# A change to a kernel

A Trainium2 kernel in raw Bass. Each change is traced through the code before it is run; then its result is given, and at the end why.

## The inputs

From the reference program:

~~~python
kernel_name = 'mk_decoder_preln_d1_seqx_r8_062bf8'
~~~

The reference program's inputs, by name, type and shape:

~~~text
x: float32 [32, 128, 128]
ctx_2048: float32 [32, 128, 256]
mask_BxS2_fk1: float32 [32, 128]
L0_attn_w_qs: float32 [128, 1024]
L0_attn_w_ks: float32 [128, 1024]
L0_attn_w_vs: float32 [128, 1024]
L0_attn_w_rel_pos_k: float32 [192, 1024]
L0_attn_rel_embed_bias: float32 [1, 8, 1, 128]
L0_attn_rel_pos_bias: float32 [1, 8, 1, 128]
L0_attn_w_out: float32 [1024, 128]
L0_attn_b_out: float32 [128]
L0_xattn_W_src: float32 [256, 256]
L0_xattn_b_src: float32 [256]
L0_xattn_W_tgt: float32 [128, 128]
L0_xattn_b_tgt: float32 [128]
L0_xattn_W_out: float32 [128, 256]
L0_xattn_b_out: float32 [128]
L0_ffn_Wqkv: float32 [6, 128, 3072]
L0_ffn_q_scale: float32 [6, 64]
L0_ffn_k_scale: float32 [6, 64]
L0_ffn_Wo: float32 [6, 1024, 128]
L0_ffn_ln_g: float32 [6, 128]
L0_ffn_ln_b: float32 [6, 128]
L0_ffn_W1: float32 [6, 128, 682]
L0_ffn_b1: float32 [6, 682]
L0_ffn_W2: float32 [6, 341, 128]
L0_ffn_b2: float32 [6, 128]
~~~

## The kernel

This version passes the check below. Parts that the changes do not touch are left out, as marked.

~~~python
import math
import numpy as np
import concourse.bass as bass
import concourse.mybir as mybir
from concourse.alu_op_type import AluOpType as ALU
from contextlib import ExitStack
F32 = mybir.dt.float32
BF16 = mybir.dt.bfloat16
F32R = mybir.dt.float32r
ACT = mybir.ActivationFunctionType
X_AXIS = mybir.AxisListType.X
B, T, D = 32, 128, 128
# ... lines 13 to 17 left out
LAYERS, HL, DL = 6, 16, 64
# ... lines 19 to 21 left out
G = 4
UNITS = B * HL // G
QUAD = 4
QUADS = B // QUAD
NQ = QUAD * T
FF_CHUNKS = [(0, 128), (128, 128), (256, FF - 256)]
OUT_CHUNKS = INNER // 128
EPS = 1e-5
# ... lines 30 to 33 left out
def positional_features():
# ... lines 35 to 43 left out
    mean = np.linspace(T / n, float(T), n, dtype=f)[None, :]
    conc = (mean / f(stddev)) ** 2
    rate = mean / f(stddev ** 2)
# ... lines 47 to 69 left out
    k = f(1.0) / scale
    return np.ascontiguousarray(np.stack([cos * q, cos * k, sin * q * sign, sin * k * sign], 1).astype(f))
def band_mask():
    i, j = np.arange(T)[:, None], np.arange(T)[None, :]
    return np.where((j <= i) & (j >= i - WINDOW), 0.0, MASKED).astype(np.float32)
def head_rows():
    return (np.arange(D)[:, None] // DX == np.arange(HX)[None, :]).astype(np.float32)
CONSTANTS = {
# ... lines 78 to 86 stand in the diff
        for k in range(period):
            emit(k, i, lambda d: True)
    for i in range(bodies - peeled_last, bodies):
        for k in range(period):
# ... lines 91 to 96 stand in the diff
          W_src, b_src, W_tgt, b_tgt, W_outx, b_outx,
          Wqkv, q_scale, k_scale, Wo, ln_g, ln_b, W1, b1, W2, b2,
          pos_feats, rotary, band, head_rows_in, eye, out):
    ctx = ExitStack()
    with ctx:
        def sb(name, shape, dt=F32):
            return ctx.enter_context(nc.sbuf_tensor(name, shape, dt))
# ... lines 104 to 107 left out
        ident = sb("ident", [128, 128])
# ... lines 109 to 111 left out
        mean_w = sb("mean_w", [128, 128])
        neg_half = sb("neg_half", [128, 2 * G])
        x_all = sb("x_all", [128, B, D])
        zT = sb("zT", [128, B, T])
# ... lines 116 to 121 left out
        own_crossed = sb("own_crossed", [128, 2, 4, 2 * G, DL])
        own = own_crossed[:, 0]
        crossed = own_crossed[:, 1]
        wqkv_raw = own_crossed[:, :, :, :, :].rearrange("p a b h n -> p (a b h n)")[:, 0:3 * INNER]
# ... lines 126 to 138 left out
        def wait_apart(eng, semaphore, value):
            eng.wait_ge(semaphore, value)
            eng.sem_inc(passed[id(eng)], 1)
# ... lines 142 to 158 left out
        mrow = sb1("mrow", [128, B, T])
        mcol = sb1("mcol", [128, B])
# ... lines 161 to 176 left out
        mask_raw = sbs("mask_raw", [B, T])
# ... lines 178 to 180 left out
        W0_LOADS = [
# ... lines 182 to 196 left out
            (ident[:, :], eye), (band_f[:, :], band),
        ]
        def setup_tensor(pe):
# ... lines 200 to 209 left out
            for h in range(H0):
                bank = banks[n[0] % 2]
                group(*[(bank[:, 128 * j:128 * j + 128], w[:, h * DK:(h + 1) * DK], ident[:, :], True, True, True)
# ... lines 213 to 226 left out
            group(*[(bank[:, (2 * c + o) * 128:(2 * c + o) * 128 + 128], src_raw[:, o, c * 128:(c + 1) * 128],
                     ident[:, :], True, True, True) for c in range(2) for o in range(2)])
            bank = banks[n[0] % 2]
            group((bank[:, 0:128], tgt_raw[:, :], ident[:, :], True, True, True),
                  (bank[:, 128:256], outx_raw[:, 0:128], ident[:, :], True, True, True),
                  (bank[:, 256:384], outx_raw[:, 128:256], ident[:, :], True, True, True),
                  (bank[:, 384:384 + B], mask_raw[:, :], ident[0:B, 0:B], True, True, True))
        def setup_vector(dve):
# ... lines 235 to 242 left out
            nc.vector.tensor_copy(ident_bf[:, :], ident[:, :]).then_inc(const_cast, 1)
            nc.vector.tensor_copy(band_bf[:, :, :], band_f[:, :].unsqueeze(1).to_broadcast([128, 2, T])).then_inc(const_cast, 1)
            for h in range(H0):
# ... lines 246 to 251 left out
                nc.vector.tensor_copy(pb_rep[:, :], pbias[:, h:h + 1].to_broadcast([128, 128])).then_inc(setup_cp, 1)
                bank = banks[n[0] % 2]
                take(lambda: nc.vector.tensor_scalar(A_w[:, h, :], bank[:, 0:128], SCORE_SCALE0, None, ALU.mult),
# ... lines 255 to 257 left out
                take(lambda: nc.vector.tensor_scalar(C_w[:, h, :], bank[:, 0:NR], SCORE_SCALE0, None, ALU.mult),
# ... lines 259 to 262 left out
            take(lambda: nc.vector.tensor_copy(tgtT[:, :], bank[:, 0:128]),
                 lambda: nc.vector.tensor_copy(outxT[:, :, :], bank[:, 128:384].rearrange("p (c n) -> p c n", c=2)),
                 lambda: nc.vector.tensor_copy(mcol[:, :], bank[:, 384:384 + B]))
# ... lines 266 to 320 left out
        def part1_sync(sp):
            def emit(k, i, on):
# ... lines 323 to 337 left out
            pipeline(sp, B, 2, 0, emit, peeled=2)
# ... lines 339 to 341 left out
        def part1_tensor(pe):
            def emit(k, i, on):
# ... lines 344 to 346 left out
                if on(0):
# ... lines 348 to 352 left out
                    nc.tensor.transpose(SMALL_T, xh[:, i0, :], ident[:, :]).then_inc(S1["xhT_mm"], 1)
                if on(1):
# ... lines 355 to 359 left out
                    for c in range(2):
                        last = nc.tensor.transpose(CTX_T[:, c * 128:c * 128 + 128], ctx_sb[:, i1, c * 128:c * 128 + 128], ident[:, :])
# ... lines 362 to 371 left out
                if on(3):
# ... lines 373 to 379 left out
                    nc.tensor.transpose(SMALL_T, zh[:, :], ident[:, :]).then_inc(S1["zT_mm"], 1)
# ... lines 381 to 400 left out
                if on(2):
                    pe.wait_ge(S1["exp2"], u2 + 1)
                    pe.wait_ge(S1["summed2"], u2 + 1)
                    for h in range(HX):
                        last = nc.tensor.transpose(W1b[h // HALF][:, h % HALF * 128:h % HALF * 128 + 128], p2[:, i2, h, :], ident[:, :])
# ... lines 406 to 411 left out
                if on(1):
# ... lines 413 to 415 left out
                    for h in range(H0):
                        last = nc.tensor.transpose(W1b[h // HALF][:, h % HALF * 128:h % HALF * 128 + 128], sc[:, i1, h, :], ident[:, :])
# ... lines 418 to 435 left out
                if on(2):
# ... lines 437 to 441 left out
                    nc.tensor.transpose(SMALL_T, upd[:, :], ident[:, :]).then_inc(S1["updT_mm"], 1)
# ... lines 443 to 449 left out
                if on(1):
# ... lines 451 to 454 left out
                    nc.tensor.transpose(SMALL_T, xh2[:, i1, :], ident[:, :]).then_inc(S1["xh2T_mm"], 1)
# ... lines 456 to 472 left out
            pipeline(pe, B, 2, 3, emit, peeled=2)
        def part1_scalar(act):
            def emit(k, i, on):
# ... lines 476 to 533 left out
            pipeline(act, B, 2, 3, emit, peeled=2)
        def part1_vector(dve):
            def batch(u):
                return bass.ds(u, 1)
            def norm_stats(src, st, mv, which, u):
                nc.vector.bn_stats(st, src).then_inc(S1["stats" + which], 1)
                wait_apart(dve, S1["stats" + which], u + 1)
                nc.vector.bn_aggr(mv, st).then_inc(S1["mean" + which], 1)
            def first_norm(u, j, again):
# ... lines 543 to 547 left out
                nc.vector.tensor_scalar(xh[:, j, :], xin, mv1[:, j, 0:1], rs1[:, j, :], ALU.subtract, ALU.mult).then_inc(S1["xh"], 1)
            def emit(k, i, on):
# ... lines 550 to 552 left out
                def pos_pair(pr):
                    dve.wait_ge(S1["pos_mm"], 4 * u0 + pr + 1)
                    nc.vector.tensor_tensor(pos_sb[:, 2 * pr:2 * pr + 2, :].rearrange("p h n -> p (h n)"), POS_PS[pr][:, 0:2 * NR],
                                            pos_c[:, 2 * pr:2 * pr + 2, :].rearrange("p h n -> p (h n)"), ALU.add).then_inc(S1["pos"], 1)
                def sum_scores(j):
                    part = sc[:, i0, HALF * j:HALF * (j + 1), :].rearrange("p h n -> p (h n)")
                    return nc.vector.tensor_tensor(part, W0[j][:, :], part, ALU.add)
                if on(2):
# ... lines 561 to 564 left out
                    for j in range(2):
                        last = nc.vector.tensor_tensor(p2[:, i2, HALF * j:HALF * (j + 1), :], W1b[j][:, :].rearrange("p (h n) -> p h n", h=HALF),
                                                       madd[:, :].unsqueeze(1).to_broadcast([128, HALF, T]), ALU.add)
# ... lines 568 to 573 left out
                    nc.vector.tensor_scalar(nmax2[:, i2, :], r2max[:, :], SCORE_SCALEX, None, ALU.mult).then_inc(S1["nmax2"], 1)
# ... lines 575 to 584 left out
                if on(0):
# ... lines 586 to 589 left out
                    for j in range(2):
                        last = nc.vector.tensor_tensor(GT[:, i0, HALF * j:HALF * (j + 1), :], W0[j][:, :].rearrange("p (h n) -> p h n", h=HALF),
                                                       u_b[:, HALF * j:HALF * (j + 1)].unsqueeze(2).to_broadcast([128, HALF, T]), ALU.add)
                    last.then_inc(S1["G"], 1)
                if on(1):
# ... lines 595 to 598 left out
                    nc.vector.scalar_tensor_tensor(kT[:, :], KQ_PS, bk[:, :], mr, ALU.add, ALU.mult).then_inc(S1["kv"], 1)
# ... lines 600 to 603 left out
                    nc.vector.tensor_tensor(vdst, V_PS.rearrange("p (h n) -> p h n", h=HX), bv_row[:, :].rearrange("p (h n) -> p h n", h=HX), ALU.add).then_inc(S1["v2b"], 1)
                    nc.vector.tensor_scalar(madd[:, :], mr, 0.0, MASKED, ALU.is_equal, ALU.mult).then_inc(S1["madd"], 1)
                    dve.wait_ge(S1["v2b"], u1 + 1)
                    nc.vector.tensor_scalar(vdst, vdst, mcol[:, batch(u1)], None, ALU.mult).then_inc(S1["v2"], 1)
                if on(-1):
                    first_norm(u0 + 1, (k + 1) % 2, reused(first, k, -1, 2))
                if on(2):
# ... lines 611 to 616 left out
                    nc.vector.tensor_tensor(upd[:, :].rearrange("p (h n) -> p h n", h=HX), o2[:, :, 0:DX],
                                            r2[:, :].unsqueeze(2).to_broadcast([128, HX, DX]), ALU.mult).then_inc(S1["upd"], 1)
                if on(1):
# ... lines 620 to 623 left out
                    nc.vector.tensor_tensor(x1[:, i1, :], O_PS, xb[:, i1, :], ALU.add).then_inc(S1["x1"], 1)
# ... lines 625 to 630 left out
                if on(1):
# ... lines 632 to 634 left out
                    nc.vector.tensor_scalar(xh2[:, i1, :], x1[:, i1, :], mv2[:, i1, 0:1], rs2[:, i1, :], ALU.subtract, ALU.mult).then_inc(S1["xh2"], 1)
                if on(0):
                    sum_scores(1).then_inc(S1["summed"], 1)
                if on(1):
# ... lines 639 to 641 left out
                    nc.vector.scalar_tensor_tensor(q2T[:, :], KQ_PS, btgt[:, :], mr, ALU.add, ALU.mult).then_inc(S1["q2T"], 1)
                if on(2):
# ... lines 644 to 646 left out
                    nc.vector.tensor_tensor(xout, O_PS, x1b[:, i2, :], ALU.add).then_inc(S1["x2"], 1)
# ... lines 648 to 652 left out
                if on(2):
# ... lines 654 to 656 left out
                    nc.vector.tensor_scalar(zh[:, :], xout, mv3[:, i2, 0:1], rs3[:, i2, :], ALU.subtract, ALU.mult).then_inc(S1["zh"], 1)
            first_norm(0, 0, False)
            pipeline(dve, B, 2, 2, emit, peeled=2, peeled_last=1)
        r2max = sb1("r2max", [128, HX])
        def part1_pool(pool):
            def rstd(mv, rs, which, u):
                wait_apart(pool, S1["mean" + which], u + 1)
                nc.gpsimd.tensor_scalar(rs, mv[:, 1:2], EPS, 0.0, ALU.add, ALU.add).then_inc(S1["shift" + which], 1)
                pool.wait_ge(S1["shift" + which], u + 1)
                nc.gpsimd.tensor_tensor(rs, rs, neg_half[:, 0:1], ALU.pow).then_inc(S1["rstd" + which], 1)
            def first_norm(u, j):
                rstd(mv1[:, j, :], rs1[:, j, :], "1", u)
            def emit(k, i, on):
# ... lines 670 to 672 left out
                if on(1):
                    pool.wait_ge(S1["rinv"], u1 + 1)
                    nc.gpsimd.tensor_tensor(sc[:, i1, :, :], sc[:, i1, :, :], rinv[:, i1, :].unsqueeze(2).to_broadcast([128, H0, T]), ALU.mult).then_inc(S1["pn"], 1)
                    nc.gpsimd.tensor_tensor(xb[:, i1, :], x_all[:, bass.ds(u1, 1), :].rearrange("p a n -> p (a n)"), bo0_row[:, :], ALU.add).then_inc(S1["xb"], 1)
# ... lines 677 to 679 left out
                    nc.gpsimd.tensor_tensor(kexp[:, :, :], kT[:, :].unsqueeze(1).to_broadcast([128, HX, T]),
                                            heads[:, :].unsqueeze(2).to_broadcast([128, HX, T]), ALU.mult).then_inc(S1["kexp"], 1)
                if on(-1):
                    first_norm(u0 + 1, (k + 1) % 2)
                if on(1):
                    rstd(mv2[:, i1, :], rs2[:, i1, :], "2", u1)
                    nc.gpsimd.tensor_tensor(x1b[:, i1, :], x1[:, i1, :], box_row[:, :], ALU.add).then_inc(S1["x1b"], 1)
                if on(2):
                    rstd(mv3[:, i2, :], rs3[:, i2, :], "3", u2)
            first_norm(0, 0)
            pipeline(pool, B, 2, 2, emit, peeled=2, peeled_last=1)
# ... lines 691 to 696 left out
        vecs = sb("vecs", [128, 3])
# ... lines 698 to 702 left out
        sq = sb("sq", [128, 2, 2 * G, DL])
# ... lines 704 to 716 left out
        xs4 = sb("xs4", [128, 2, QUAD, T])
        xc = sb("xc", [128, 2, NQ])
        xsq = sb("xsq", [128, 2, NQ])
        var_sb = sb("var_sb", [128, QUAD])
        rstd_rep = sb("rstd_rep", [128, QUAD, T])
        xn0 = sb("xn0", [128, NQ])
        xn_f = sb("xn_f", [128, NQ])
        xn_hi = sb("xn_hi", [128, 2, NQ], F32R)
        xn_lo = sb("xn_lo", [128, 2, NQ], F32R)
        xn = (xn_hi, xn_lo)
# ... lines 727 to 729 left out
        res = sb("res", [128, 2, QUAD, D])
        L = {n: sem("l_" + n) for n in (
            "w_attn w_ffn wqkv_hi wqkv_split w1_hi w1_split tab xs_hi xs proj_qk proj square ssum clamp rn own_crossed rot0 rot v T1 qkT S mx nm exp T2 pT PV ri o OT oT WO res").split()}
        Fm = {n: sem("f_" + n) for n in (
            "xs4 mean_mm xc sq var_mm var rstd rstd_rep rstd_mm xn0 xn_f xn_hi xn ga gelu u y_mm res").split()}
# ... lines 735 to 737 left out
        ATTN_LOADS, FFN_LOADS = 4, 10
# ... lines 739 to 743 left out
        def layer_loads(sp):
            def load_attention(l):
                if not isinstance(l, int):
                    wait_apart(sp, L["proj"], l * UNITS)
                    wait_apart(sp, L["rot0"], l * UNITS)
                    wait_apart(sp, L["tab"], l)
                    wait_apart(sp, L["WO"], l * B)
                lay = bass.ds(l, 1)
                sp.dma_start(wqkv_raw, Wqkv[lay].rearrange("a p n -> p (a n)")).then_inc(L["w_attn"], 16)
                sp.dma_start(wo[:, :, :], Wo[lay].rearrange("a (c p) n -> p (a c) n", p=128)).then_inc(L["w_attn"], 16)
                sp.dma_start(qk_scl[:, 0, :], q_scale[lay].rearrange("a n -> (a n)").partition_broadcast(128)).then_inc(L["w_attn"], 16)
                sp.dma_start(qk_scl[:, 1, :], k_scale[lay].rearrange("a n -> (a n)").partition_broadcast(128)).then_inc(L["w_attn"], 16)
            def load_ffn(l):
                lay = bass.ds(l, 1)
                if not isinstance(l, int):
                    wait_apart(sp, Fm["res"], l * QUADS)
                sp.dma_start(w1_raw[:, :], W1[lay].rearrange("a p n -> p (a n)")).then_inc(L["w_ffn"], 16)
                sp.dma_start(w2[:, 0:2, :], W2[lay, 0:256].rearrange("a (c p) n -> p (a c) n", p=128)).then_inc(L["w_ffn"], 16)
                sp.dma_start(w2[0:FF - 256, 2, :], W2[lay, 256:FF].rearrange("a p n -> p (a n)")).then_inc(L["w_ffn"], 16)
                for j, v in enumerate((ln_g, ln_b, b2)):
                    sp.dma_start(vecs[:, j:j + 1], v[lay].rearrange("a p -> p a")).then_inc(L["w_ffn"], 16)
                for half in range(2):
                    sp.dma_start(b1c[:, half, 0:2], b1[lay, half * FF:half * FF + 256].rearrange("a (c p) -> p (a c)", p=128)).then_inc(L["w_ffn"], 16)
                    sp.dma_start(b1c[0:FF - 256, half, 2:3], b1[lay, half * FF + 256:(half + 1) * FF].rearrange("a p -> p a")).then_inc(L["w_ffn"], 16)
            return load_attention, load_ffn
        def split_product(out_ap, lhsT, rhs):
# ... lines 770 to 776 stand in the diff
                def n(d):
                    return U + first + (k - d)
                if on(0):
                    bt = k // UB % 2
                    if k % UB == 0:
                        pe.wait_ge(L["xs"], NB + batch_of(i, k, 0) + 1)
                    if reused(first, k, 0, 2):
                        pe.wait_ge(L["own_crossed"], n(0) - 1)
# ... lines 785 to 787 left out
                if on(3):
# ... lines 789 to 791 left out
                    for c in range(4):
                        last = nc.tensor.transpose(qkT_ps[:, c * T:(c + 1) * T], rot[:, (k - 3) % 4, 2 * c:2 * c + 2, :].rearrange("p h n -> p (h n)"), ident[:, :])
                    last.then_inc(L["T1"], 1)
                if on(7):
# ... lines 796 to 798 left out
                    if on(9) and (k - 9) % UB == UB - 1:
                        pe.wait_ge(L["res"], NB + batch_of(i, k, 9) + 1)
                    for c in range(2):
                        last = nc.tensor.transpose(oT_ps[:, c * T:(c + 1) * T], o_sb[:, (k - 7) % 2, 2 * c:2 * c + 2, :].rearrange("p h n -> p (h n)"), ident[:, :])
# ... lines 803 to 820 left out
                if on(5):
# ... lines 822 to 824 left out
                    for h in range(G):
                        last = nc.tensor.transpose(pT_ps[:, h * T:(h + 1) * T], p[:, (k - 5) % 2, h, :], ident[:, :])
# ... lines 827 to 836 left out
                if on(8) and (k - 8) % UB == UB - 1:
                    pe.wait_ge(L["oT"], n(8) + 1)
                    if on(7):
                        pe.wait_ge(L["oT"], n(7) + 1)
                    for c in range(OUT_CHUNKS):
                        slot = (k - 8 - (UB - 1) + c // 2) % 8
                        last = nc.tensor.matmul(y_ps, wo[:, c, :], oT[:, slot, c % 2 * T:(c % 2 + 1) * T], start=(c == 0), stop=(c == OUT_CHUNKS - 1))
# ... lines 844 to 853 stand in the diff
                def n(d):
                    return U + first + (k - d)
                if on(3):
                    act.wait_ge(L["T1"], n(3) + 1)
                    if reused(first, k, 3, 2):
                        act.wait_ge(L["S"], n(3) - 1)
                    nc.scalar.activation(qkT[:, (k - 3) % 2, :, :].rearrange("p c n -> p (c n)"), qkT_ps[:, :], ACT.Copy).then_inc(L["qkT"], 1)
                if on(7):
                    act.wait_ge(L["OT"], n(7) + 1)
                    nc.scalar.activation(oT[:, (k - 7) % 8, :], oT_ps, ACT.Copy).then_inc(L["oT"], 1)
                if on(0):
                    act.wait_ge(L["proj_qk"], n(0) + 1)
                    if reused(first, k, 0, 2):
                        act.wait_ge(L["ssum"], n(0) - 1)
                    nc.scalar.activation(sq[:, k % 2, :, :].rearrange("p h n -> p (h n)"), banks[k % 2][:, :], ACT.Square).then_inc(L["square"], 1)
                if on(0):
                    act.wait_ge(L["proj"], n(0) + 1)
                    if reused(first, k, 0, 8):
                        act.wait_ge(L["PV"], n(0) - 7)
                    nc.scalar.activation(v_sb[:, k % 8, :, 0:DL], v_ps.rearrange("p (h n) -> p h n", h=G), ACT.Copy).then_inc(L["v"], 1)
                if on(4):
                    act.wait_ge(L["nm"], n(4) + 1)
                    if reused(first, k, 4, 2):
                        act.wait_ge(L["T2"], n(4) - 1)
                    for h in range(G):
# ... lines 879 to 889 stand in the diff
                hi, lo = (x[:, j, :] for x in xs)
                nc.vector.tensor_copy(hi[0:64, :], z[0:64, :])
                nc.vector.tensor_copy(hi[64:128, 1:T], z[64:128, 0:T - 1]).then_inc(L["xs_hi"], 1)
                dve.wait_ge(L["xs_hi"], NB + b + 1)
                nc.vector.tensor_tensor(lo[0:64, :], z[0:64, :], hi[0:64, :].bitcast(F32), ALU.subtract)
                nc.vector.tensor_tensor(lo[64:128, 1:T], z[64:128, 0:T - 1], hi[64:128, 1:T].bitcast(F32), ALU.subtract).then_inc(L["xs"], 1)
            def emit(k, i, on):
                first = 8 * i
                def n(d):
                    return U + first + (k - d)
                if on(1):
# ... lines 901 to 905 left out
                    nc.vector.tensor_tensor(own[:, j4, :, :].rearrange("p (a h) n -> p a h n", a=2), qk,
                                            rot_tab[:, 0:2, :].unsqueeze(2).to_broadcast([128, 2, G, DL]), ALU.mult)
                    nc.vector.tensor_tensor(crossed[:, j4, :, :].rearrange("p (a h) n -> p a h n", a=2), qk,
                                            rot_tab[:, 2:4, :].unsqueeze(2).to_broadcast([128, 2, G, DL]), ALU.mult).then_inc(L["own_crossed"], 1)
                    if reused(first, k, 1, 2):
                        dve.wait_ge(L["clamp"], n(1) - 1)
                    nc.vector.tensor_reduce(ss[:, j, :], sq[:, j, :, :], X_AXIS, ALU.add).then_inc(L["ssum"], 1)
                if on(4):
# ... lines 914 to 919 left out
                    nc.vector.tensor_tensor(nm[:, j, :, :], mx[:, j, :, :].rearrange("p o h -> p h o"),
                                            rn[:, (k - 4) % 8, 0:G].rearrange("p (h o) -> p h o", o=2), ALU.mult).then_inc(L["nm"], 1)
# ... lines 922 to 926 left out
                if on(6):
# ... lines 928 to 934 left out
                    nc.vector.tensor_tensor(o_sb[:, j, :, :], pv[:, :, 0:DL], ri[:, j, :].unsqueeze(2).to_broadcast([128, G, DL]), ALU.mult).then_inc(L["o"], 1)
                if on(8) and (k - 8) % UB == UB - 1:
# ... lines 937 to 939 left out
                    nc.vector.tensor_tensor(zb, y_ps, zb, ALU.add).then_inc(L["res"], 1)
                if on(-2) and (k + 2) % UB == 0:
                    if reused(first, k, -2, 2 * UB):
                        dve.wait_ge(L["proj"], n(-2) - UB)
                    shifted_batch(batch_of(i, k, -2), (k + 2) // UB % 2)
            dve.wait_ge(L["w_attn"], 16 * ATTN_LOADS * (l + 1))
            for a in range(2):
                last = nc.vector.tensor_tensor(rot_tab[:, 2 * a:2 * a + 2, :], rot_base[:, 2 * a:2 * a + 2, :], qk_scl[:, :, :], ALU.mult)
# ... lines 948 to 954 stand in the diff
                first = 8 * i
                def n(d):
                    return U + first + (k - d)
                j, j4 = k % 2, k % 4
                wait_apart(pool, L["ssum"], n(0) + 1)
                nc.gpsimd.tensor_scalar(ssc[:, j, :], ss[:, j, :], 1e-24, 0.0, ALU.max, ALU.add).then_inc(L["clamp"], 1)
                pool.wait_ge(L["clamp"], n(0) + 1)
                if reused(first, k, 0, 8):
                    pool.wait_ge(L["exp"], n(0) - 7)
                nc.gpsimd.tensor_tensor(rn[:, k % 8, :], ssc[:, j, :], neg_half[:, 0:2 * G], ALU.pow).then_inc(L["rn"], 1)
                pool.wait_ge(L["own_crossed"], n(0) + 1)
# ... lines 966 to 968 left out
                nc.gpsimd.tensor_tensor(rot[:, j4, :, 0:hl], own[:, j4, :, 0:hl], crossed[:, j4, :, hl:DL], ALU.add)
                nc.gpsimd.tensor_tensor(rot[:, j4, :, hl:DL], own[:, j4, :, hl:DL], crossed[:, j4, :, 0:hl], ALU.add).then_inc(L["rot0"], 1)
                pool.wait_ge(L["rn"], n(0) + 1)
                pool.wait_ge(L["rot0"], n(0) + 1)
                nc.gpsimd.tensor_tensor(rot[:, j4, G:2 * G, :], rot[:, j4, G:2 * G, :],
                                        rn[:, k % 8, G:2 * G].unsqueeze(2).to_broadcast([128, G, DL]), ALU.mult).then_inc(L["rot"], 1)
            pipeline(pool, UNITS, 8, 0, emit)
        mean_ps, var_ps, yf_ps = banks[0], banks[1], banks[7]
        def ffn_tensor(pe, l):
            Q = l * QUADS
            def emit(k, i, on):
                first = 2 * i
                def n(d):
                    return Q + first + (k - d)
                def gate_value(c):
                    turn = 3 * n(2) + c
                    g_ps, a_ps = gate_banks(c, k)
                    c0, m = FF_CHUNKS[c]
                    if not (isinstance(first, int) and 3 * (first + k - 2) + c < 2):
                        pe.wait_ge(Fm["u"], turn - 1)
                    xq = [x[:, k % 2, :] for x in xn]
# ... lines 990 to 1015 stand in the diff
                    pe.wait_ge(Fm["u"], 3 * n(3) + 3)
                    for c, (c0, m) in enumerate(FF_CHUNKS):
                        last = nc.tensor.matmul(yf_ps[:, :], w2[0:m, c, :], uf[0:m, (k - 3) % 2, c, :], start=(c == 0), stop=(c == 2))
# ... lines 1019 to 1027 stand in the diff
        def ffn_scalar(act, l):
            Q = l * QUADS
            def emit(k, i, on):
                first = 2 * i
# ... lines 1032 to 1041 stand in the diff
                        act.wait_ge(Fm["ga"], turn + 1)
                        g_ps, _ = gate_banks(c, k)
                        t = (3 * (k % 2) + c) % 2
# ... lines 1045 to 1052 stand in the diff
                first = 2 * i
# ... lines 1054 to 1081 stand in the diff
                    dve.wait_ge(Fm["y_mm"], n(3) + 1)
                    zb = zT[:, bass.ds((first + (k - 3)) * QUAD, QUAD), :].rearrange("p a n -> p (a n)")
# ... lines 1084 to 1089 stand in the diff
                c0, m = FF_CHUNKS[c]
                t = (3 * (k % 2) + c) % 2
                _, a_ps = gate_banks(c, k)
# ... lines 1093 to 1103 stand in the diff
            raw = wqkv_raw[:, cols]
            hi, lo = (w[:, :, :].rearrange("p a n -> p (a n)")[:, cols] for w in wqkv)
            nc.gpsimd.tensor_copy(hi, raw).then_inc(L["wqkv_hi"], 1)
            pool.wait_ge(L["wqkv_hi"], l * QUADS + e + 1)
            nc.gpsimd.tensor_tensor(lo, raw, hi.bitcast(F32), ALU.subtract).then_inc(L["wqkv_split"], 1)
        def ffn_pool(pool, l, has_next):
            Q = l * QUADS
            wait_apart(pool, L["w_ffn"], 16 * FFN_LOADS * (l + 1))
# ... lines 1112 to 1126 stand in the diff
                if reused(first, k, 0, 2):
                    act.wait_ge(O["T_mm"], first + k - 1)
                nc.scalar.activation(zq[:, k % 2, :], zT[:, bass.ds((first + k) * QUAD, QUAD), :].rearrange("p a n -> p (a n)"), ACT.Copy).then_inc(O["copied"], 1)
            act.wait_ge(Fm["res"], LAYERS * QUADS)
            pipeline(act, QUADS, 2, 0, emit, peeled=2)
        def final_tensor(pe):
            def emit(k, i, on):
# ... lines 1134 to 1137 left out
                for a in range(QUAD):
                    last = nc.tensor.transpose(banks[k % 2][:, a * 128:(a + 1) * 128], zq[:, k % 2, a * 128:(a + 1) * 128], ident[:, :])
                last.then_inc(O["T_mm"], 1)
            pipeline(pe, QUADS, 2, 0, emit, peeled=2)
        def final_vector(dve):
            def emit(k, i, on):
# ... lines 1144 to 1147 left out
                nc.vector.tensor_tensor(res[:, k % 2, :, :].rearrange("p a n -> p (a n)"), banks[k % 2][:, :],
                                        x_all[:, bass.ds((first + k) * QUAD, QUAD), :].rearrange("p a n -> p (a n)"), ALU.add).then_inc(O["added"], 1)
            pipeline(dve, QUADS, 2, 0, emit, peeled=2)
        def final_sync(sp):
            def emit(k, i, on):
                first = 2 * i
                wait_apart(sp, O["added"], first + k + 1)
                sp.dma_start(out[bass.ds((first + k) * QUAD, QUAD)].rearrange("b t d -> t b d"), res[:, k % 2, :, :]).then_inc(O_stored[k % 2], 16)
            pipeline(sp, QUADS, 2, 0, emit, peeled=2)
            for stored in O_stored:
                sp.wait_ge(stored, 16 * QUADS // 2)
# ... lines 1159 to 1178 left out
            final_sync(sp)
        @block.tensor
        def _(pe):
            setup_tensor(pe)
            pe.wait_ge(setup_ev, SETUP_RESULTS)
            part1_tensor(pe)
            pe.wait_ge(S1["zT"], B)
# ... lines 1186 to 1193 stand in the diff
            nc.vector.memset(mean_w[:, :], 1.0 / D).then_inc(const_set, 1)
            setup_vector(dve)
            dve.wait_ge(setup_ev, SETUP_RESULTS)
            nc.vector.memset(v2[:, :, :, DX:DX + 1], 1.0).then_inc(ones_set, 1)
            dve.wait_ge(ones_set, 1)
            dve.wait_ge(loaded_x, 64)
            part1_vector(dve)
            dve.wait_ge(S1["zT"], B)
            nc.vector.nop().then_inc(part1_done, 1)
            dve.wait_ge(part1_done, 4)
            nc.vector.memset(v_sb[:, :, :, DL:DL + 1], 1.0).then_inc(ones_set, 1)
            nc.vector.memset(xs4[64:128, :, :, 0:1], 0.0).then_inc(zeroed, 1)
            dve.wait_ge(ones_set, 2)
            dve.wait_ge(zeroed, 1)
            for x in xs:
                nc.vector.tensor_copy(x[64:128, :, 0:1], xs4[64:128, :, 0, 0:1]).then_inc(zeroed, 1)
# ... lines 1210 to 1217 stand in the diff
            act.wait_ge(setup_ev, SETUP_RESULTS)
            part1_scalar(act)
            act.wait_ge(S1["zT"], B)
# ... lines 1221 to 1228 stand in the diff
            nc.gpsimd.memset(neg_half[:, :], -0.5).then_inc(half_set, 1)
            pool.wait_ge(half_set, 1)
            wait_apart(pool, L["w_attn"], 16 * ATTN_LOADS)
            for e in range(QUADS):
                split_wqkv(pool, 0, e)
            pool.wait_ge(setup_ev, SETUP_RESULTS)
            pool.wait_ge(loaded_x, 64)
            part1_pool(pool)
            pool.wait_ge(S1["zT"], B)
# ... lines 1238 to 1249 left out
def kernel(**inputs):
# ... lines 1251 to 1258 left out
    args.append(nc.dram_tensor("out_0", (B, T, D), F32, kind="ExternalOutput").ap())
# ... lines 1260 to 1262 left out
~~~

## The check

Each version is built for the chip and then run in the instruction-level simulator with its race detector on. The run must end, and the outputs must be finite and agree with the reference within bounds. A version can fail by a data race, a semaphore race, a deadlock, NaN or inf, wrong values, a read of memory that it has not written, or a refusal by the build. The simulator fills memory that was never written with NaN and refuses most reads of bytes that still belong to an earlier tile.

## Change 1, to the kernel above

~~~diff
--- before.py
+++ after.py
@@ -78,9 +78,9 @@
     "pos_feats": positional_features, "rotary": rotary_tables, "band": band_mask, "head_rows": head_rows,
     "eye": lambda: np.eye(128, dtype=np.float32),
 }
-def pipeline(eng, units, period, max_skew, emit, peeled=1, peeled_last=0):
+def pipeline(eng, units, period, max_skew, emit, peeled=1, peeled_last=0, done=0, beside=None):
     bodies = units // period
-    for i in range(peeled):
+    for i in range(done, peeled):
         for k in range(period):
             emit(k, i, lambda d, i=i, k=k: 0 <= i * period + k - d < units)
     with eng.Fori(peeled, bodies - peeled_last) as i:
@@ -91,6 +91,8 @@
             emit(k, i, lambda d, i=i, k=k: i * period + k - d < units)
     for k in range(max_skew):
         emit(k, bodies, lambda d, k=k: k - d < 0)
+        if beside:
+            beside(k)
 def reused(first, k, d, depth):
     return not (isinstance(first, int) and first + k - d < depth)
 def build(nc, x, ctx_in, mask, w_qs, w_ks, w_vs, w_rel, emb_bias, pos_bias, w_out0, b_out0,
@@ -770,7 +772,7 @@
             nc.tensor.matmul(out_ap, lhsT[1], rhs[0], start=True, stop=False)
             nc.tensor.matmul(out_ap, lhsT[0], rhs[1], start=False, stop=False)
             return nc.tensor.matmul(out_ap, lhsT[0], rhs[0], start=False, stop=True)
-        def attention_tensor(pe, l):
+        def attention_tensor(pe, l, beside):
             U, NB = l * UNITS, l * B
             def emit(k, i, on):
                 first = 8 * i
@@ -844,10 +846,10 @@
                     last.then_inc(L["WO"], 1)
             pe.wait_ge(L["w_attn"], 16 * ATTN_LOADS * (l + 1))
             pe.wait_ge(L["wqkv_split"], QUADS * (l + 1))
-            pipeline(pe, UNITS, 8, 8, emit, peeled=2)
+            pipeline(pe, UNITS, 8, 8, emit, peeled=2, beside=beside)
         def batch_of(i, k, d):
             return 2 * i + (k - d) // UB
-        def attention_scalar(act, l):
+        def attention_scalar(act, l, beside):
             U = l * UNITS
             def emit(k, i, on):
                 first = 8 * i
@@ -879,11 +881,11 @@
                         last = nc.scalar.activation(p[:, (k - 4) % 2, h, :], s_ps[:, h % 2, h // 2 * T:(h // 2 + 1) * T], ACT.Exp,
                                                     bias=nm[:, (k - 4) % 2, h // 2, h % 2:h % 2 + 1], scale=rn[:, (k - 4) % 8, h:h + 1])
                     last.then_inc(L["exp"], 1)
-            pipeline(act, UNITS, 8, 8, emit)
+            pipeline(act, UNITS, 8, 8, emit, beside=beside)
         def shift_copy(dst, src, width):
             nc.vector.tensor_copy(dst[0:64], src[0:64])
             return nc.vector.tensor_copy(dst[64:128, :, 1:T], src[64:128, :, 0:T - 1])
-        def attention_vector(dve, l):
+        def attention_vector(dve, l, beside):
             U, NB = l * UNITS, l * B
             def shifted_batch(b, j):
                 z = zT[:, bass.ds(b, 1), :].rearrange("p a n -> p (a n)")
@@ -948,7 +950,7 @@
             last.then_inc(L["tab"], 1)
             dve.wait_ge(L["tab"], l + 1)
             shifted_batch(0, 0)
-            pipeline(dve, UNITS, 8, 8, emit, peeled_last=1)
+            pipeline(dve, UNITS, 8, 8, emit, peeled_last=1, beside=beside)
         def attention_pool(pool, l):
             U = l * UNITS
             def emit(k, i, on):
@@ -990,26 +992,15 @@
                     split_product(g_ps[0:m, :], [w[:, FF + c0:FF + c0 + m] for w in w1], xq)
                     split_product(a_ps[0:m, :], [w[:, c0:c0 + m] for w in w1], xq).then_inc(Fm["ga"], 1)
                 if on(0):
-                    pe.wait_ge(Fm["xs4"], n(0) + 1)
-                    if reused(first, k, 0, 1):
-                        pe.wait_ge(Fm["xc"], n(0))
-                    nc.tensor.matmul(mean_ps[:, :], mean_w[:, :], xs4[:, k % 2, :, :].rearrange("p a n -> p (a n)"), start=True, stop=True).then_inc(Fm["mean_mm"], 1)
-                if on(1):
-                    pe.wait_ge(Fm["sq"], n(1) + 1)
-                    if reused(first, k, 1, 1):
-                        pe.wait_ge(Fm["xn0"], n(1))
-                    for a in range(QUAD):
-                        last = nc.tensor.matmul(var_ps[:, a:a + 1], xsq[:, (k - 1) % 2, a * T:(a + 1) * T], mean_w[:, 0:1], start=True, stop=True)
-                    last.then_inc(Fm["var_mm"], 1)
+                    mean(first, k)
+                if on(1):
+                    variance(first, k - 1)
                 if on(2):
                     pe.wait_ge(Fm["xn"], n(2) + 1)
                     gate_value(0)
                     gate_value(1)
                 if on(1):
-                    pe.wait_ge(Fm["rstd_rep"], n(1) + 1)
-                    for a in range(QUAD):
-                        last = nc.tensor.matmul(var_ps[:, a * T:(a + 1) * T], rstd_rep[:, a, :], ident[:, :], start=True, stop=True)
-                    last.then_inc(Fm["rstd_mm"], 1)
+                    spread_roots(first, k - 1)
                 if on(3):
                     if reused(first, k, 3, 1):
                         pe.wait_ge(Fm["res"], n(3))
@@ -1019,9 +1010,37 @@
                     last.then_inc(Fm["y_mm"], 1)
                 if on(2):
                     gate_value(2)
-            pe.wait_ge(L["w_ffn"], 16 * FFN_LOADS * (l + 1))
-            pe.wait_ge(L["w1_split"], l + 1)
-            pipeline(pe, QUADS, 2, 3, emit, peeled=2)
+            def mean(first, k):
+                pe.wait_ge(Fm["xs4"], Q + first + k + 1)
+                if reused(first, k, 0, 1):
+                    pe.wait_ge(Fm["xc"], Q + first + k)
+                nc.tensor.matmul(mean_ps[:, :], mean_w[:, :], xs4[:, k % 2, :, :].rearrange("p a n -> p (a n)"), start=True, stop=True).then_inc(Fm["mean_mm"], 1)
+            def variance(first, k):
+                pe.wait_ge(Fm["sq"], Q + first + k + 1)
+                if reused(first, k, 0, 1):
+                    pe.wait_ge(Fm["xn0"], Q + first + k)
+                for a in range(QUAD):
+                    last = nc.tensor.matmul(var_ps[:, a:a + 1], xsq[:, k % 2, a * T:(a + 1) * T], mean_w[:, 0:1], start=True, stop=True)
+                last.then_inc(Fm["var_mm"], 1)
+            def spread_roots(first, k):
+                pe.wait_ge(Fm["rstd_rep"], Q + first + k + 1)
+                for a in range(QUAD):
+                    last = nc.tensor.transpose(var_ps[:, a * T:(a + 1) * T], rstd_rep[:, a, :], ident[:, :])
+                last.then_inc(Fm["rstd_mm"], 1)
+            def beside(k):
+                if k == 2:
+                    pe.wait_ge(L["own_crossed"], (l + 1) * UNITS)
+                    mean(0, 0)
+                if k == 4:
+                    variance(0, 0)
+                    mean(0, 1)
+                if k == 6:
+                    spread_roots(0, 0)
+            def rest():
+                pe.wait_ge(L["w_ffn"], 16 * FFN_LOADS * (l + 1))
+                pe.wait_ge(L["w1_split"], l + 1)
+                pipeline(pe, QUADS, 2, 3, emit, peeled=2, done=1)
+            return beside, rest
         def gate_banks(c, k):
             t = (3 * (k % 2) + c) % 2
             return banks[2 + 2 * t], banks[3 + 2 * t]
@@ -1032,10 +1051,7 @@
                 def n(d):
                     return Q + first + (k - d)
                 if on(0):
-                    act.wait_ge(Fm["xc"], n(0) + 1)
-                    if reused(first, k, 0, 2):
-                        act.wait_ge(Fm["var_mm"], n(0) - 1)
-                    nc.scalar.activation(xsq[:, k % 2, :], xc[:, k % 2, :], ACT.Square).then_inc(Fm["sq"], 1)
+                    squares(first, k)
                 if on(2):
                     for c, (c0, m) in enumerate(FF_CHUNKS):
                         turn = 3 * n(2) + c
@@ -1045,8 +1061,18 @@
                         if not (isinstance(first, int) and 3 * (first + k - 2) + c < 2):
                             act.wait_ge(Fm["u"], turn - 1)
                         nc.scalar.activation(gel[0:m, t, :], g_ps[0:m, :], ACT.Gelu, bias=b1c[0:m, 1, c:c + 1], scale=1.0).then_inc(Fm["gelu"], 1)
-            act.wait_ge(L["w_ffn"], 16 * FFN_LOADS * (l + 1))
-            pipeline(act, QUADS, 2, 3, emit, peeled=2)
+            def squares(first, k):
+                act.wait_ge(Fm["xc"], Q + first + k + 1)
+                if reused(first, k, 0, 2):
+                    act.wait_ge(Fm["var_mm"], Q + first + k - 1)
+                nc.scalar.activation(xsq[:, k % 2, :], xc[:, k % 2, :], ACT.Square).then_inc(Fm["sq"], 1)
+            def beside(k):
+                if k in (3, 5):
+                    squares(0, k // 2 - 1)
+            def rest():
+                act.wait_ge(L["w_ffn"], 16 * FFN_LOADS * (l + 1))
+                pipeline(act, QUADS, 2, 3, emit, peeled=2, done=1)
+            return beside, rest
         def ffn_vector(dve, l):
             Q = l * QUADS
             def emit(k, i, on):
@@ -1054,28 +1080,17 @@
                 def n(d):
                     return Q + first + (k - d)
                 if on(0):
-                    dve.wait_ge(Fm["mean_mm"], n(0) + 1)
-                    dve.wait_ge(Fm["xs4"], n(0) + 1)
-                    nc.vector.tensor_tensor(xc[:, k % 2, :], xs4[:, k % 2, :, :].rearrange("p a n -> p (a n)"), mean_ps[:, :], ALU.subtract).then_inc(Fm["xc"], 1)
-                if on(1):
-                    dve.wait_ge(Fm["var_mm"], n(1) + 1)
-                    nc.vector.tensor_scalar(var_sb[:, :], var_ps[:, 0:QUAD], EPS, None, ALU.add).then_inc(Fm["var"], 1)
+                    centre(first, k)
+                if on(1):
+                    shift_variance(first, k - 1)
                 if on(2):
                     value_chunk(k, first, n, 0)
                 if on(1):
-                    dve.wait_ge(Fm["rstd"], n(1) + 1)
-                    nc.vector.tensor_copy(rstd_rep[:, :, :], var_sb[:, :].unsqueeze(2).to_broadcast([128, QUAD, T])).then_inc(Fm["rstd_rep"], 1)
+                    repeat_roots(first, k - 1)
                 if on(2):
                     value_chunk(k, first, n, 1)
                 if on(1):
-                    dve.wait_ge(Fm["rstd_mm"], n(1) + 1)
-                    nc.vector.tensor_tensor(xn0[:, :], xc[:, (k - 1) % 2, :], var_ps[:, :], ALU.mult).then_inc(Fm["xn0"], 1)
-                    dve.wait_ge(Fm["xn0"], n(1) + 1)
-                    nc.vector.tensor_scalar(xn_f[:, :], xn0[:, :], vecs[:, 0:1], vecs[:, 1:2], ALU.mult, ALU.add).then_inc(Fm["xn_f"], 1)
-                    dve.wait_ge(Fm["xn_f"], n(1) + 1)
-                    nc.vector.tensor_copy(xn_hi[:, (k - 1) % 2, :], xn_f[:, :]).then_inc(Fm["xn_hi"], 1)
-                    dve.wait_ge(Fm["xn_hi"], n(1) + 1)
-                    nc.vector.tensor_tensor(xn_lo[:, (k - 1) % 2, :], xn_f[:, :], xn_hi[:, (k - 1) % 2, :].bitcast(F32), ALU.subtract).then_inc(Fm["xn"], 1)
+                    norm(first, k - 1)
                 if on(-1):
                     shifted_quad(first + k + 1, (k + 1) % 2)
                 if on(3):
@@ -1084,6 +1099,26 @@
                     nc.vector.scalar_tensor_tensor(zb, yf_ps[:, :], vecs[:, 2:3], zb, ALU.add, ALU.add).then_inc(Fm["res"], 1)
                 if on(2):
                     value_chunk(k, first, n, 2)
+            def centre(first, k):
+                dve.wait_ge(Fm["mean_mm"], Q + first + k + 1)
+                dve.wait_ge(Fm["xs4"], Q + first + k + 1)
+                nc.vector.tensor_tensor(xc[:, k % 2, :], xs4[:, k % 2, :, :].rearrange("p a n -> p (a n)"), mean_ps[:, :], ALU.subtract).then_inc(Fm["xc"], 1)
+            def shift_variance(first, k):
+                dve.wait_ge(Fm["var_mm"], Q + first + k + 1)
+                nc.vector.tensor_scalar(var_sb[:, :], var_ps[:, 0:QUAD], EPS, None, ALU.add).then_inc(Fm["var"], 1)
+            def repeat_roots(first, k):
+                dve.wait_ge(Fm["rstd"], Q + first + k + 1)
+                nc.vector.tensor_copy(rstd_rep[:, :, :], var_sb[:, :].unsqueeze(2).to_broadcast([128, QUAD, T])).then_inc(Fm["rstd_rep"], 1)
+            def norm(first, k):
+                done = Q + first + k + 1
+                dve.wait_ge(Fm["rstd_mm"], done)
+                nc.vector.tensor_tensor(xn0[:, :], xc[:, k % 2, :], var_ps[:, :], ALU.mult).then_inc(Fm["xn0"], 1)
+                dve.wait_ge(Fm["xn0"], done)
+                nc.vector.tensor_scalar(xn_f[:, :], xn0[:, :], vecs[:, 0:1], vecs[:, 1:2], ALU.mult, ALU.add).then_inc(Fm["xn_f"], 1)
+                dve.wait_ge(Fm["xn_f"], done)
+                nc.vector.tensor_copy(xn_hi[:, k % 2, :], xn_f[:, :]).then_inc(Fm["xn_hi"], 1)
+                dve.wait_ge(Fm["xn_hi"], done)
+                nc.vector.tensor_tensor(xn_lo[:, k % 2, :], xn_f[:, :], xn_hi[:, k % 2, :].bitcast(F32), ALU.subtract).then_inc(Fm["xn"], 1)
             def shifted_quad(q, j):
                 shift_copy(xs4[:, j, :, :], zT[:, bass.ds(q * QUAD, QUAD), :], NQ).then_inc(Fm["xs4"], 1)
             def value_chunk(k, first, n, c):
@@ -1093,11 +1128,28 @@
                 dve.wait_ge(Fm["gelu"], 3 * n(2) + c + 1)
                 nc.vector.scalar_tensor_tensor(uf[0:m, k % 2, c, :], a_ps[0:m, :], b1c[0:m, 0, c:c + 1], gel[0:m, t, :],
                                                ALU.add, ALU.mult).then_inc(Fm["u"], 1)
-            dve.wait_ge(L["w_ffn"], 16 * FFN_LOADS * (l + 1))
-            dve.wait_ge(L["res"], (l + 1) * B)
-            shifted_quad(0, 0)
-            pipeline(dve, QUADS, 2, 3, emit, peeled=2, peeled_last=1)
-            dve.wait_ge(Fm["res"], (l + 1) * QUADS)
+            def beside(k):
+                if k in (0, 1):
+                    dve.wait_ge(L["res"], l * B + (k + 1) * QUAD)
+                    shifted_quad(k, k)
+                if k == 2:
+                    centre(0, 0)
+                if k == 4:
+                    shift_variance(0, 0)
+                    centre(0, 1)
+                if k == 5:
+                    dve.wait_ge(L["res"], l * B + 3 * QUAD)
+                    shifted_quad(2, 0)
+                if k == 6:
+                    repeat_roots(0, 0)
+                if k == 7:
+                    dve.wait_ge(L["w_ffn"], 16 * FFN_LOADS * (l + 1))
+                    norm(0, 0)
+            def rest():
+                dve.wait_ge(L["res"], (l + 1) * B)
+                pipeline(dve, QUADS, 2, 3, emit, peeled=2, peeled_last=1, done=1)
+                dve.wait_ge(Fm["res"], (l + 1) * QUADS)
+            return beside, rest
         WQ = 3 * INNER // QUADS
         def split_wqkv(pool, l, e):
             cols = bass.ds(e * WQ, WQ)
@@ -1112,15 +1164,16 @@
             nc.gpsimd.tensor_copy(w1_hi[:, :], w1_raw[:, :]).then_inc(L["w1_hi"], 1)
             pool.wait_ge(L["w1_hi"], l + 1)
             nc.gpsimd.tensor_tensor(w1_lo[:, :], w1_raw[:, :], w1_hi[:, :].bitcast(F32), ALU.subtract).then_inc(L["w1_split"], 1)
-            if has_next:
-                pool.wait_ge(L["w_attn"], 16 * ATTN_LOADS * (l + 2))
             def emit(k, i, on):
                 first = 2 * i
-                pool.wait_ge(Fm["var"], Q + first + k + 1)
-                nc.gpsimd.tensor_tensor(var_sb[:, :], var_sb[:, :], neg_half[:, 0:QUAD], ALU.pow).then_inc(Fm["rstd"], 1)
-                if has_next:
-                    split_wqkv(pool, l + 1, first + k)
-            pipeline(pool, QUADS, 2, 0, emit, peeled=2)
+                if on(0):
+                    pool.wait_ge(Fm["var"], Q + first + k + 1)
+                    nc.gpsimd.tensor_tensor(var_sb[:, :], var_sb[:, :], neg_half[:, 0:QUAD], ALU.pow).then_inc(Fm["rstd"], 1)
+                if has_next and on(1):
+                    if not reused(first, k, 1, 1):
+                        wait_apart(pool, L["w_attn"], 16 * ATTN_LOADS * (l + 2))
+                    split_wqkv(pool, l + 1, first + k - 1)
+            pipeline(pool, QUADS, 2, 1, emit, peeled=2)
         def final_scalar(act):
             def emit(k, i, on):
                 first = 2 * i
@@ -1186,8 +1239,9 @@
             nc.tensor.nop().then_inc(part1_done, 1)
             pe.wait_ge(const_cast, 2)
             with pe.Fori(0, LAYERS) as l:
-                attention_tensor(pe, l)
-                ffn_tensor(pe, l)
+                ffn_start, ffn_rest = ffn_tensor(pe, l)
+                attention_tensor(pe, l, ffn_start)
+                ffn_rest()
             final_tensor(pe)
         @block.vector
         def _(dve):
@@ -1210,8 +1264,9 @@
             dve.wait_ge(zeroed, 3)
             dve.wait_ge(rot_in, 16)
             with dve.Fori(0, LAYERS) as l:
-                attention_vector(dve, l)
-                ffn_vector(dve, l)
+                ffn_start, ffn_rest = ffn_vector(dve, l)
+                attention_vector(dve, l, ffn_start)
+                ffn_rest()
             final_vector(dve)
         @block.scalar
         def _(act):
@@ -1221,8 +1276,9 @@
             nc.scalar.nop().then_inc(part1_done, 1)
             act.wait_ge(part1_done, 4)
             with act.Fori(0, LAYERS) as l:
-                attention_scalar(act, l)
-                ffn_scalar(act, l)
+                ffn_start, ffn_rest = ffn_scalar(act, l)
+                attention_scalar(act, l, ffn_start)
+                ffn_rest()
             final_scalar(act)
         @block.gpsimd
         def _(pool):
~~~

### Trace

1. The diff in order.
- `pipeline`: gains `done` (the first peeled body) and `beside(k)`, called after each epilogue step.
- `attention_tensor/scalar/vector`: pass `beside` through.
- `ffn_tensor`: `mean`, `variance` and `spread_roots` become functions (banks 0 and 1, `xs4`, `xsq`, `rstd_rep`). `spread_roots` uses `transpose` where it used `matmul`. `beside` works at k=2, 4, 6, and `rest` starts at `done=1`.
- `ffn_scalar`: `squares` (`xc` to `xsq`), beside at k=3 and 5.
- `ffn_vector`: `centre`, `shift_variance`, `repeat_roots`, `norm`, beside at k=0, 1, 2, 4, 5, 6, 7. The `w_ffn` wait moves to k=7.
- `ffn_pool`: skew 1. The `w_attn` wait moves behind the first root.
- Block bodies: the closures are made before attention, and `rest` is called after it.

2. Is every skipped FFN instruction issued once? `range(1, 2)` drops body i=0, steps 0 and 1.
- PE dropped mean 0, mean 1, variance 0, spread 0. `beside` gives mean 0 (k=2), variance 0 and mean 1 (k=4), spread 0 (k=6).
- ACT dropped squares 0 and 1. k=3 gives `3//2-1`=0 and k=5 gives 1.
- DVE dropped quads 0, 1, 2, centre 0 and 1, shift/repeat/norm 0. All appear, at k=0, 1, 2, 4, 5, 6, 7.

No step is lost or doubled.

3. Index shift by `k - 1`. At step 2 (first=2, k=0), `variance(2, -1)` uses slot `(-1) % 2` = 1, as `(k-1)%2` did, and waits `sq >= Q+2`. `reused(2,-1,0,1)` tests 1<1, which is false, so it waits `xn0 >= Q+1`. `norm(2,-1)` writes xn slot 1. In the loop, the counts and slots are those of the removed code.

4. Can mean 0 hit bank 0 while attention still uses it? The projection fills `banks[k % 2][:, :]`, whole banks 0 and 1, and `on(0)` is false in the epilogue. Since every unit covers all 512 columns, nothing else can live there. The last readers are DVE's rotation products and ACT's Square. PE waits `own_crossed >= (l+1)*UNITS`, met by DVE's epilogue step 0 (unit 127). Does that also cover Square? The start of DVE's block (901-905) is left out, but the `tensor_reduce` over `sq` after the products has only a `clamp` wait between, so the wait on `square` must precede the products. The `own_crossed` increment then follows Square of unit 127. Bank 1, first written by variance 0 at k=4, is behind the same wait.

5. Reuse of banks 0 and 1 inside the FFN start. Mean 1 waits `xc >= Q+1`, so centre 0 has read bank 0. Spread 0 waits `rstd_rep >= Q+1`, which follows `shift_variance` reading `var_ps[:, 0:QUAD]`, by way of Pool's `rstd`. Variance 1 waits `xn0 >= Q+1`. No two engines meet on either bank.

6. `transpose` for `matmul` in `spread_roots`. By the Trainium skill's TensorE page a transpose is `in.T @ identity`, the old product's value. Operands are fp32 SBUF [128,128] and `ident`; the output is an fp32 128-column slice. Four slices fill one bank, and nothing accumulates, so a cleared `has_written` bit costs nothing.

7. Are `zT` bytes final when the quads are copied early? Batch b is finished at step 4b+11; epilogue step 0 is step 128, so batches 0 to 29 are written. Quad 0 waits `res >= l*B+4`, quad 1 waits 8, quad 2 waits 12. All are DVE's own earlier increments, so the waits pass at once and order the read after the write. Quad 2 overwrites `xs4` slot 0: centre 0 waited `mean_mm >= Q+1`, so PE has read it. Quad 3 comes in `rest`, after `res >= (l+1)*B`, and centre 2 waited `mean_mm`.

8. Slots from the previous layer. `xsq` skips its reuse wait for first=0, and `xc` and `xs4` have none. DVE ended the previous layer at `Fm["res"] >= ...`, which comes after its `var_mm` and `mean_mm` waits, so each old reader is done before DVE writes. ACT's squares follow through `xc`. This closes.

9. Do the stalls form a cycle? By step:
- DVE k=0 gives xs4 1 and own_crossed 128.
- PE k=2 gives mean_mm 1.
- DVE k=2 gives xc 1.
- ACT k=3 gives sq 1.
- PE k=4 gives var_mm 1 and mean_mm 2.
- DVE k=4 gives var 1 and xc 2; ACT k=5 gives sq 2.
- DVE k=6 needs Pool's rstd 1 and gives rstd_rep 1.
- PE k=6 gives rstd_mm 1.
- DVE k=7 runs norm 0.

Attention's printed dependencies go to the same or an earlier step (`oT` d=7 before WO d=8, `o` d=6 before OT d=7), and `beside` comes last in a step. All arrows point forward.

10. Can Pool reach `rstd` 1 in time? It needs its 128 units, which need DVE epilogue step 0, then `w_ffn` of layer l and the w1 split. `load_ffn(l)` waits only `Fm["res"] >= l*QUADS`, met by the previous layer. The SP call order (1159-1178) is left out; both loaders treat an integer l as the unguarded first load. The dangerous wait is `w_attn` for l+2, because that load needs `WO >= (l+1)*B`, which PE gives only at k=7, behind spread 0. It now sits in step 1, after roots 0 and 1. Root 1 needs `var` Q+2 from DVE's `rest`, which needs no split of the next layer's `wqkv`. This closes.

11. Pool's skewed split. On(1) at i=0, k=1 gives e=0 with `not reused(0,1,1,1)`, so one `wait_apart`. At i=1, k=0 the test is 1<1, so no wait. The loop gives e=3 to 6, and the epilogue (4, k=0) gives 8+0-1=7 with `on(0)` false. Eight splits raise `wqkv_hi` and `wqkv_split` as before. `load_attention` waits on `proj` and `rot0`, and the next layer's products into `own_crossed`, which share the raw data's bytes, come behind PE's `wqkv_split` wait, so the raw data cannot be overwritten early.

12. FFN parameters. `norm(0,0)` reads `vecs` after `w_ffn >= 160*(l+1)` at k=7, and `value_chunk` follows on DVE. PE and ACT keep their waits in `rest`, ahead of `w1` and `b1c`.

13. Gate banks 2 to 5 and `yf_ps`. PE's first gate waits `xn >= Q+1`, issued by DVE after its emit(7) with the last `res`. That `res` follows WO, which follows ACT's `oT` copy and DVE's `o`; earlier ACT reads feed PE matmuls. So attention's readers are finished.

14. Names: `mean`, `centre` and the others are local functions defined before `rest` runs. `gate_banks` exists before the blocks call it. No allocation is added.

15. Weighing. The riskiest access is PE's mean 0 into bank 0 during the attention epilogue, closed by `pe.wait_ge(L["own_crossed"], (l + 1) * UNITS)`. The riskiest stall is Pool's root, closed by moving the `w_attn` wait behind it. No fault was found; what remains is the unseen SP order and the unseen waits. The forecast is a pass.

Verdict before the run: it passes the check (chance of passing: 84 in 100).

### Result

The version passed the check.

## Why change 1 passed

A near version deadlocked:

~~~text
DeadlockException: Deadlock detected!
simulate(): machine quiescent with 42 timeline(s) still parked — deadlock:
  core 0 I-212: parked on SemWait { wait: SyncWait { sync_type: semaphore, id: 212, ant_name: Some("l_WO"), wait_mode: sem_ge_reg, wait_value: None, wait_reg: Some("SP_tmp_209") }, receive_overhead_ns: 0 }
  core 0 I-2245: parked on SemWait { wait: SyncWait { sync_type: semaphore, id: 221, ant_name: Some("f_rstd_rep"), wait_mode: sem_ge_reg, wait_value: None, wait_reg: Some("PE_tmp_2163") }, receive_overhead_ns: 29 }
[cut]
~~~

From that version to this one:

~~~diff
--- before.py
+++ after.py
@@ -1165,13 +1165,14 @@
             pool.wait_ge(L["w1_hi"], l + 1)
             nc.gpsimd.tensor_tensor(w1_lo[:, :], w1_raw[:, :], w1_hi[:, :].bitcast(F32), ALU.subtract).then_inc(L["w1_split"], 1)
-            if has_next:
-                pool.wait_ge(L["w_attn"], 16 * ATTN_LOADS * (l + 2))
             def emit(k, i, on):
                 first = 2 * i
-                pool.wait_ge(Fm["var"], Q + first + k + 1)
-                nc.gpsimd.tensor_tensor(var_sb[:, :], var_sb[:, :], neg_half[:, 0:QUAD], ALU.pow).then_inc(Fm["rstd"], 1)
-                if has_next:
-                    split_wqkv(pool, l + 1, first + k)
-            pipeline(pool, QUADS, 2, 0, emit, peeled=2)
+                if on(0):
+                    pool.wait_ge(Fm["var"], Q + first + k + 1)
+                    nc.gpsimd.tensor_tensor(var_sb[:, :], var_sb[:, :], neg_half[:, 0:QUAD], ALU.pow).then_inc(Fm["rstd"], 1)
+                if has_next and on(1):
+                    if not reused(first, k, 1, 1):
+                        wait_apart(pool, L["w_attn"], 16 * ATTN_LOADS * (l + 2))
+                    split_wqkv(pool, l + 1, first + k - 1)
+            pipeline(pool, QUADS, 2, 1, emit, peeled=2)
         def final_scalar(act):
             def emit(k, i, on):
~~~

The likeliest break was a stall across engines, because PE now needs the first root before it ends attention. In `beside`, PE's k=6 call `spread_roots(0, 0)` waits on `Fm["rstd_rep"]`. DVE raises that only after Pool's `pow` has raised `Fm["rstd"]`. PE's `L["WO"]` count reaches `(l + 1) * B` only in the attention epilogue at k=7, behind that call. SP's `load_attention` for the next layer waits `wait_apart(sp, L["WO"], l * B)` before it issues the loads that raise `L["w_attn"]`.

The near version kept `pool.wait_ge(L["w_attn"], 16 * ATTN_LOADS * (l + 2))` ahead of Pool's first root. That closes the ring: Pool waits for SP, SP for PE's WO, PE for DVE's `rstd_rep`, DVE for Pool. The message names two links: I-212 parked on `l_WO` through an SP register, and I-2245 on `f_rstd_rep` through a PE register. The Pool and DVE links are cut from it and follow from the code.

This version puts the wait under `on(1)`, one step after `Fm["rstd"]` is first raised, so PE can finish WO before Pool stops. In the kernel before the change the early wait was safe, since PE started the FFN after all of WO. The rule, that a wait must not precede work its own producer needs, comes from the code.

On a chip. No chip run of this version is shown, and a pass in the simulator leaves that open.

The trace in hindsight. Step 10 decided it: the `w_attn` load "needs `WO >= (l+1)*B`, which PE gives only at k=7, behind spread 0", and the wait now follows the first root. The near run confirms that ring.

Step 10 also says the wait "now sits in step 1, after roots 0 and 1"; `on(0)` precedes `on(1)` in `emit`, so that is right. Step 11 recounts correctly: eight splits, e=0 to 7, one wait.

Step 4 inferred the `square` wait from left-out lines 901-905, step 9 relied on left-out attention waits, and step 10 left SP's call order open. The pass settles these for the simulator's run only.

To carry over. When one engine's work is moved ahead of the end of an earlier phase, check every wait in front of the producers it now needs: a wait for a load that is itself released by the end of that phase closes a ring.
